# A change to a kernel

A Trainium2 kernel in Tile for eight cores. Each change is traced through the code before it is run; then its result is given, and at the end why.

## The inputs

From the reference program:

~~~python
kernel_name = 'mk_macaron_d1_jaxref_r4_fb561a'
~~~

The reference program's inputs, by name, type and shape, before any split over the cores:

~~~text
L0_attn_x: bfloat16 [8, 1024, 256]
L0_attn_w_qkv: bfloat16 [768, 256]
L0_attn_w_proj: bfloat16 [256, 256]
L0_attn_b_proj: bfloat16 [256]
L0_ffn_gate_w: bfloat16 [16, 256]
L0_ffn_gate_b: bfloat16 [16]
L0_ffn_We1: bfloat16 [16, 256, 128]
L0_ffn_be1: bfloat16 [16, 128]
L0_ffn_We2: bfloat16 [16, 128, 256]
L0_ffn_be2: bfloat16 [16, 256]
L0_ffn_We3: bfloat16 [16, 256, 128]
L0_ffn_be3: bfloat16 [16, 128]
L0_ffn_ws1: bfloat16 [256, 256]
L0_ffn_bs1: bfloat16 [256]
L0_ffn_ws2: bfloat16 [256, 256]
L0_ffn_bs2: bfloat16 [256]
L0_ffn_ws3: bfloat16 [256, 256]
L0_ffn_bs3: bfloat16 [256]
~~~

## The kernel

This version passes the check below.

~~~python
import concourse.bass as bass
import concourse.tile as tile
from concourse import mybir
from concourse.masks import make_identity
from concourse.kernels.custom_comms.mesh import tile_mesh_allgather_device
F32 = mybir.dt.float32
BF = mybir.dt.bfloat16
U32 = mybir.dt.uint32
ALU = mybir.AluOpType
ACTF = mybir.ActivationFunctionType
AX = mybir.AxisListType
P = 128
NT = 4
E = 16
C = 256
HT = NT * P
GROUPS = [list(range(8))]
def input_shard_spec():
    return {"L0_attn_x": (("core_a", "core_b"), "hbm", None)}
def flat(ap):
    return ap.rearrange("p a d -> p (a d)")
def kernel(tc, ins, outs):
    nc = tc.nc
    out = outs[0]
    x_in = ins["L0_attn_x"]
    from contextlib import ExitStack
    ORDER = mybir.DependencyInfo(mybir.DependencyClass.NoSync, mybir.DependencyReason.DATA)
    with ExitStack() as ctx:
        cst = ctx.enter_context(tc.tile_pool(name="cst", bufs=1))
        wk = ctx.enter_context(tc.tile_pool(name="wk", bufs=2))
        sm = ctx.enter_context(tc.tile_pool(name="sm", bufs=2))
        hp = ctx.enter_context(tc.tile_pool(name="hp", bufs=4))
        up = ctx.enter_context(tc.tile_pool(name="up", bufs=22))
        ps_h = ctx.enter_context(tc.tile_pool(name="ps_h", bufs=3, space=bass.MemoryType.PSUM))
        ps_g = ctx.enter_context(tc.tile_pool(name="ps_g", bufs=1, space=bass.MemoryType.PSUM))
        ps_y = ctx.enter_context(tc.tile_pool(name="ps_y", bufs=2, space=bass.MemoryType.PSUM))
        ps_m = ctx.enter_context(tc.tile_pool(name="ps_m", bufs=2, space=bass.MemoryType.PSUM))
        dr = ctx.enter_context(tc.tile_pool(name="dr", bufs=2, space=bass.MemoryType.DRAM))
        xv = x_in.rearrange("b (p j) d -> p b (j d)", j=NT)
        xb = cst.tile([P, 2, NT, C], BF, name="xb")
        nc.sync.dma_start(out=flat(xb[:, 0, :, :]), in_=xv[:, 0, :])
        gw_r = cst.tile([E, C], BF, name="gw_r")
        nc.scalar.dma_start(out=gw_r[:], in_=ins["L0_ffn_gate_w"][:, :])
        b_r = cst.tile([36, P], BF, name="b_r")
        nc.scalar.dma_start(out=b_r[0:16, :], in_=ins["L0_ffn_be1"][:, :])
        nc.scalar.dma_start(out=b_r[16:32, :], in_=ins["L0_ffn_be3"][:, :])
        nc.scalar.dma_start(out=b_r[32:34, :], in_=ins["L0_ffn_bs1"][:].rearrange("(m p) -> m p", m=2))
        nc.scalar.dma_start(out=b_r[34:36, :], in_=ins["L0_ffn_bs3"][:].rearrange("(m p) -> m p", m=2))
        gb = cst.tile([P, E], BF, name="gb")
        nc.scalar.dma_start(out=gb[:], in_=ins["L0_ffn_gate_b"][:].rearrange("(o e) -> o e", o=1).to_broadcast([P, E]))
        ws1 = cst.tile([P, 2, 256], BF, name="ws1")
        ws3 = cst.tile([P, 2, 256], BF, name="ws3")
        ws2 = cst.tile([P, 2, 256], BF, name="ws2")
        nc.sync.dma_start(out=ws1[:], in_=ins["L0_ffn_ws1"][:, :].rearrange("(p c) i -> p c i", c=2))
        nc.sync.dma_start(out=ws3[:], in_=ins["L0_ffn_ws3"][:, :].rearrange("(p c) i -> p c i", c=2))
        we1 = cst.tile([P, E, 2, P], BF, name="we1")
        we3 = cst.tile([P, E, 2, P], BF, name="we3")
        we2 = cst.tile([P, E, C], BF, name="we2")
        G = 4
        def load_h(g):
            sl = slice(g * G, (g + 1) * G)
            nc.sync.dma_start(
                out=we1[:, sl].rearrange("p e c i -> p e (c i)"),
                in_=ins["L0_ffn_We1"][sl].rearrange("e (p c) i -> p e (c i)", c=2),
            )
            nc.sync.dma_start(
                out=we3[:, sl].rearrange("p e c i -> p e (c i)"),
                in_=ins["L0_ffn_We3"][sl].rearrange("e (p c) i -> p e (c i)", c=2),
            )
        def load_y(g):
            sl = slice(g * G, (g + 1) * G)
            nc.sync.dma_start(out=we2[:, sl, :], in_=ins["L0_ffn_We2"][sl].rearrange("e p d -> p e d"))
        load_h(0)
        nc.sync.dma_start(out=flat(xb[:, 1, :, :]), in_=xv[:, 1, :])
        load_h(1)
        nc.sync.dma_start(out=ws2[:], in_=ins["L0_ffn_ws2"][:, :].rearrange("(m p) d -> p m d", m=2))
        load_y(0)
        load_h(2)
        load_y(1)
        load_h(3)
        load_y(2)
        load_y(3)
        be2r = cst.tile([64, C], BF, name="be2r")
        nc.scalar.dma_start(
            out=be2r[:],
            in_=ins["L0_ffn_be2"][:, :].rearrange("e (o d) -> e o d", o=1).to_broadcast([E, 4, C]),
        )
        bs2r = cst.tile([1, 2, C], BF, name="bs2r")
        nc.scalar.dma_start(out=bs2r[:], in_=ins["L0_ffn_bs2"][:].rearrange("(a o d) -> a o d", a=1, o=1).to_broadcast([1, 2, C]))
        bpr = cst.tile([1, 2, C], BF, name="bpr")
        nc.scalar.dma_start(out=bpr[:], in_=ins["L0_attn_b_proj"][:].rearrange("(a o d) -> a o d", a=1, o=1).to_broadcast([1, 2, C]))
        wq_r = cst.tile([P, 6, C], BF, name="wq_r")
        nc.sync.dma_start(out=wq_r[:], in_=ins["L0_attn_w_qkv"][:, :].rearrange("(o p) c -> p o c", p=P))
        wp_r = cst.tile([P, 2, C], BF, name="wp_r")
        nc.sync.dma_start(out=wp_r[:], in_=ins["L0_attn_w_proj"][:, :].rearrange("(o p) c -> p o c", p=P))
        eps_t = cst.tile([P, 2], F32, name="eps_t")
        nc.gpsimd.memset(eps_t[:], 1e-5)
        mhalf = cst.tile([P, 2], F32, name="mhalf")
        nc.gpsimd.memset(mhalf[:], -0.5)
        ident = cst.tile([P, P], BF, name="ident")
        make_identity(nc, ident[:])
        iota16 = cst.tile([P, E], F32, name="iota16")
        nc.gpsimd.iota(iota16[:], pattern=[[1, E]], base=0, channel_multiplier=0, allow_small_or_imprecise_dtypes=True)
        ones = cst.tile([1, P], BF, name="ones")
        nc.gpsimd.memset(ones[:], 1.0)
        vv = cst.tile([P, 2, NT, 2, 129], BF, name="vv")
        nc.gpsimd.memset(vv[:, :, :, :, 128:129].rearrange("p h j c o -> p (h j c) o"), 1.0)
        ltm = cst.tile([P, 4, 4], F32, name="ltm")
        nc.gpsimd.memset(ltm[:], 0.0)
        for g in range(1, 4):
            nc.gpsimd.memset(ltm[:, g, 0:g], 1e-30)
        warm = cst.tile([P, HT], BF, name="warm")
        nc.vector.memset(warm[:], 0.0)
        wps = ps_h.tile([P, HT], F32, tag="h", name="wps")
        for _ in range(10):
            nc.tensor.matmul(wps[:], lhsT=warm[:, 0:P], rhs=warm[:], start=True, stop=True)
        gwT = cst.tile([P, 2, E], BF, name="gwT")
        bT = cst.tile([P, 36], F32, name="bT")
        def small_weights():
            pt = ps_m.tile([P, 4, P], BF, tag="m", name="pt")
            for c in range(2):
                nc.tensor.transpose(pt[:, 0, c * E : (c + 1) * E], gw_r[:, c::2], ident[0:E, 0:E])
            nc.tensor.transpose(pt[:, 1, 0:36], b_r[:], ident[0:36, 0:36])
            nc.vector.tensor_copy(gwT[:], pt[:, 0, 0 : 2 * E].rearrange("p (c e) -> p c e", c=2))
            nc.vector.tensor_copy(bT[:], pt[:, 1, 0:36])
        be2m = cst.tile([64, 4, C], BF, name="be2m")
        bm = cst.tile([P, 8, 16], F32, name="bm")
        def late_constants():
            mask4 = cst.tile([64, 4], F32, name="mask4")
            nc.vector.tensor_reduce(
                mask4[:], ident[0:64, 0:64].rearrange("p (e j) -> p j e", j=4), axis=AX.X, op=ALU.add
            )
            for j in range(NT):
                nc.vector.tensor_scalar(be2m[:, j, :], be2r[:], mask4[:, j : j + 1], None, op0=ALU.mult)
            nc.vector.tensor_reduce(
                bm[:, :, 0:1], ident[:].rearrange("p (h e) -> p h e", e=16), axis=AX.X, op=ALU.add
            )
            nc.vector.tensor_copy(bm[:, :, 1:16], bm[:, :, 0:1].to_broadcast([P, 8, 15]))
        wqT = cst.tile([P, 2, 768], BF, name="wqT")
        wpT = cst.tile([P, 2, C], BF, name="wpT")
        def attn_weights():
            for c in range(2):
                for half in range(2):
                    pw = ps_m.tile([P, 4, P], BF, tag="m", name="pw")
                    for k in range(3):
                        nc.tensor.transpose(pw[:, k, :], wq_r[:, 3 * half + k, c::2], ident[:])
                    nc.scalar.copy(wqT[:, c, half * 384 : (half + 1) * 384], pw[:, 0:3, :].rearrange("p a b -> p (a b)"))
                pw = ps_m.tile([P, 4, P], BF, tag="m", name="pw")
                for k in range(2):
                    nc.tensor.transpose(pw[:, k, :], wp_r[:, k, c * P : (c + 1) * P], ident[:])
                nc.scalar.copy(wpT[:, c, :], pw[:, 0:2, :].rearrange("p a b -> p (a b)"))
        def layernorm(src):
            tT = wk.tile([P, 2, HT], BF, tag="hT", name="hT", bufs=4)
            for b in range(2):
                st = sm.tile([P, 2, 6], F32, tag="st", name="st", bufs=4)
                mv = sm.tile([P, 2, 2], F32, tag="mv", name="mv", bufs=4)
                ve = sm.tile([P, 2], F32, tag="ve", name="ve", bufs=4)
                rs = sm.tile([P, 2], F32, tag="rs", name="rs", bufs=4)
                hi = wk.tile([P, 2, C], BF, tag="hi", name="hi", bufs=4)
                for i in range(2):
                    nc.vector.bn_stats(st[:, i, :], src[:, 2 * b + i, :])
                    nc.vector.bn_aggr(mv[:, i, :], st[:, i, :])
                nc.gpsimd.tensor_tensor(ve[:], mv[:, :, 1], eps_t[:], op=ALU.add)
                nc.gpsimd.tensor_tensor(rs[:], ve[:], mhalf[:], op=ALU.pow)
                for i in range(2):
                    nc.vector.tensor_scalar(
                        hi[:, i, :], src[:, 2 * b + i, :], mv[:, i, 0:1], rs[:, i : i + 1], op0=ALU.subtract, op1=ALU.mult
                    )
                pp = ps_m.tile([P, 2, 2, P], BF, tag="m", name="pp")
                for i in range(2):
                    for c in range(2):
                        nc.tensor.transpose(pp[:, c, i, :], hi[:, i, c::2], ident[:])
                dst = tT[:, :, 2 * b * P : (2 * b + 2) * P]
                src_ps = pp[:].rearrange("p c i t -> p c (i t)")
                if b == 0:
                    nc.scalar.copy(dst, src_ps)
                else:
                    last = nc.vector.tensor_copy(dst, src_ps)
            return tT, last
        sh = [P, NT, E]
        def T(shape, name, dt=F32):
            return sm.tile(shape, dt, tag=name, name=name)
        def gate(hT):
            pg = ps_g.tile([P, NT, E], F32, tag="g", name="pg")
            for j in range(NT):
                for c in range(2):
                    nc.tensor.matmul(
                        pg[:, j, :], lhsT=hT[:, c, j * P : (j + 1) * P], rhs=gwT[:, c, :], start=(c == 0), stop=(c == 1)
                    )
            mx = T([P, NT, 1], "mx")
            nc.vector.tensor_reduce(mx[:], pg[:], axis=AX.X, op=ALU.max)
            lg = T(sh, "lg")
            nc.vector.tensor_tensor(lg[:], pg[:], mx[:].to_broadcast(sh), op=ALU.subtract)
            ex = T(sh, "ex")
            th = T(sh, "th")
            nc.scalar.activation(th[:], lg[:], ACTF.Tanh, scale=0.5)
            rd = T(sh, "rd")
            nc.vector.tensor_scalar(rd[:], th[:], -1.0, 1.0, op0=ALU.mult, op1=ALU.add)
            nc.vector.reciprocal(rd[:], rd[:])
            nc.vector.scalar_tensor_tensor(ex[:], th[:], 1.0, rd[:], op0=ALU.add, op1=ALU.mult)
            su = T([P, NT, 1], "su")
            nc.vector.tensor_reduce(su[:], ex[:], axis=AX.X, op=ALU.add)
            nc.vector.reciprocal(su[:], su[:])
            pr = T(sh, "pr")
            nc.vector.tensor_tensor(pr[:], ex[:], su[:].to_broadcast(sh), op=ALU.mult)
            sc = T(sh, "sc")
            nc.vector.tensor_tensor(
                sc[:], pr[:], gb[:].rearrange("p (o e) -> p o e", o=1).to_broadcast(sh), op=ALU.add
            )
            v = sc[:].rearrange("p j (q two) -> p (j q) two", two=2)
            m = T([P, NT * 4, 2], "m2")
            s = T([P, NT * 4, 2], "s2")
            nc.vector.tensor_tensor(flat(m[:]), v[:, :, 0], v[:, :, 1], op=ALU.max)
            nc.vector.tensor_tensor(flat(s[:]), v[:, :, 0], v[:, :, 1], op=ALU.add)
            gs = T([P, NT, 4], "gs")
            g2 = T([P, NT * 4], "g2")
            nc.vector.tensor_tensor(flat(gs[:]), m[:, :, 0], m[:, :, 1], op=ALU.add)
            nc.vector.tensor_tensor(g2[:], s[:, :, 0], s[:, :, 1], op=ALU.max)
            nc.vector.tensor_tensor(flat(gs[:]), flat(gs[:]), g2[:], op=ALU.max)
            sh4 = [P, NT, 4, 4]
            other = gs[:].rearrange("p j (o g) -> p j o g", o=1).to_broadcast(sh4)
            mine = gs[:].rearrange("p j (g o) -> p j g o", o=1).to_broadcast(sh4)
            gt = T(sh4, "gt")
            nc.vector.tensor_tensor(gt[:], mine, other, op=ALU.subtract)
            nc.vector.tensor_tensor(
                gt[:], gt[:], ltm[:].rearrange("p (o a) b -> p o a b", o=1).to_broadcast(sh4), op=ALU.is_lt
            )
            rk = T([P, NT, 4, 1], "rk")
            nc.vector.tensor_reduce(rk[:], gt[:], axis=AX.X, op=ALU.add)
            nc.vector.tensor_scalar(rk[:], rk[:], 1.5, -1e30, op0=ALU.is_gt, op1=ALU.mult)
            nc.vector.tensor_tensor(
                sc[:].rearrange("p j (g e) -> p j g e", g=4),
                sc[:].rearrange("p j (g e) -> p j g e", g=4),
                rk[:].to_broadcast(sh4),
                op=ALU.add,
            )
            v8 = T([P, NT, 8], "v8")
            i8 = T([P, NT, 8], "i8", U32)
            for j in range(NT):
                nc.vector.max_with_indices(v8[:, j, :], i8[:, j, :], sc[:, j, :])
            oh = T([P, 2, NT, E], "oh")
            nc.vector.tensor_tensor(
                oh[:],
                iota16[:].rearrange("p (a o e) -> p a o e", a=1, o=1).to_broadcast([P, 2, NT, E]),
                i8[:, :, 0:2].rearrange("p j (k o) -> p k j o", o=1).to_broadcast([P, 2, NT, E]),
                op=ALU.is_equal,
            )
            nc.vector.tensor_tensor(oh[:, 0, :, :], oh[:, 0, :, :], oh[:, 1, :, :], op=ALU.add)
            cm = T([P, E, NT], "cm", BF)
            nc.vector.tensor_tensor(cm[:].rearrange("p e j -> p j e"), oh[:, 0, :, :], pr[:], op=ALU.mult)
            pc = ps_g.tile([64, P], BF, tag="g", name="pc")
            nc.tensor.transpose(pc[:], flat(cm[:]), ident[:])
            cT = sm.tile([64, P], BF, tag="cT", name="cT", bufs=4)
            nc.vector.tensor_copy(cT[:], pc[:])
            cd = dr.tile([64, P], BF, tag="cd", name="cd")
            nc.sync.dma_start(out=cd[:], in_=cT[:])
            cb = wk.tile([P, E, HT], BF, tag="cb", name="cb")
            cdf = cd[:].rearrange("a b -> (a b)").rearrange("(o f) -> o f", o=1)
            for g in range(4):
                nc.sync.dma_start(
                    out=flat(cb[:, 4 * g : 4 * g + 4, :]),
                    in_=cdf[:, g * 4 * HT : (g + 1) * 4 * HT].to_broadcast([P, 4 * HT]),
                )
            return cT, cb
        EXCH = 7
        UNITS = [("s", 0), ("s", 1)] + [("e", e) for e in range(E)]
        def unit_u(n, hT, after=None):
            kind, e = UNITS[n]
            p1 = ps_h.tile([P, HT], F32, tag="h", name="p1")
            p3 = ps_h.tile([P, HT], F32, tag="h", name="p3")
            for c in range(2):
                w = we1[:, e, c, :] if kind == "e" else ws1[:, c, e * P : (e + 1) * P]
                nc.tensor.matmul(p1[:], lhsT=w, rhs=hT[:, c, :], start=(c == 0), stop=(c == 1))
            for c in range(2):
                w = we3[:, e, c, :] if kind == "e" else ws3[:, c, e * P : (e + 1) * P]
                nc.tensor.matmul(p3[:], lhsT=w, rhs=hT[:, c, :], start=(c == 0), stop=(c == 1))
            col = e if kind == "e" else 32 + e
            col3 = 16 + e if kind == "e" else 34 + e
            s = hp.tile([P, HT], BF, tag="s", name="s")
            nc.scalar.activation(s[:], p1[:], ACTF.Silu, bias=bT[:, col : col + 1])
            u = up.tile([P, HT], BF, tag="u", name="u")
            if n % 2 == 1:
                t3 = hp.tile([P, HT], BF, tag="t3", name="t3")
                nc.scalar.activation(t3[:], p3[:], ACTF.Identity, bias=bT[:, col3 : col3 + 1])
                i = nc.vector.tensor_tensor(u[:], t3[:], s[:], op=ALU.mult)
            else:
                i = nc.vector.scalar_tensor_tensor(u[:], p3[:], bT[:, col3 : col3 + 1], s[:], op0=ALU.add, op1=ALU.mult)
            if after is not None:
                tc.add_manual_dep(i.ins, after.ins.name, ORDER, reason="the exchanged sums come first")
            return u
        def unit_c(n, u, cb):
            kind, e = UNITS[n]
            if kind == "e":
                nc.vector.tensor_tensor(u[:], u[:], cb[:, e, :], op=ALU.mult)
        def w2(n):
            kind, e = UNITS[n]
            return we2[:, e, :] if kind == "e" else ws2[:, e, :]
        def experts(hT, cT, cb, after=None):
            py = []
            for b in range(2):
                t = ps_y.tile([P, 2, C], F32, tag="y", name="py")
                nc.tensor.matmul(
                    flat(t[:]), lhsT=ones[:], rhs=flat(bs2r[:]), start=True, stop=False, skip_group_check=True
                )
                py.append(t)
            for n in range(len(UNITS)):
                u = unit_u(n, hT, after if n >= EXCH else None)
                unit_c(n, u, cb)
                for j in range(NT):
                    nc.tensor.matmul(
                        py[j // 2][:, j % 2, :], lhsT=u[:, j * P : (j + 1) * P], rhs=w2(n), start=False, stop=False, skip_group_check=True
                    )
            for j in range(NT):
                nc.tensor.matmul(
                    py[j // 2][:, j % 2, :], lhsT=cT[:], rhs=be2m[:, j, :], start=False, stop=True, skip_group_check=True
                )
            return py
        def residual(dst, py, src, b):
            nc.vector.scalar_tensor_tensor(
                flat(dst[:, 2 * b : 2 * b + 2, :]), flat(py[:]), 0.5, flat(src[:, 2 * b : 2 * b + 2, :]), op0=ALU.mult, op1=ALU.add
            )
        pid = nc.vector.partition_id()
        pair = pid // 2
        eps = 1.1920928955078125e-07
        bmf = flat(bm[:])
        def attention(h, x2, x3):
            nT, _ = layernorm(x2)
            for j in range(NT):
                pk = ps_m.tile([P, 512], F32, tag="m", name="pk")
                for k in range(2):
                    nc.tensor.matmul(pk[:], lhsT=nT[:, k, j * P : (j + 1) * P], rhs=wqT[:, k, 256:768], start=(k == 0), stop=(k == 1))
                kk = hp.tile([P, 256], BF, tag="kk", name="kk")
                nc.scalar.activation(kk[:], pk[:, 0:256], ACTF.Relu)
                nc.vector.tensor_copy(vv[:, h, j, :, 0:128], pk[:, 256:512].rearrange("p (c d) -> p c d", c=2))
                if j == 0:
                    kks = []
                kks.append(kk)
            cs = sm.tile([P, 2, 17], F32, tag="cs", name="cs")
            for c in range(2):
                pcx = ps_m.tile([P, 129], F32, tag="m", name="pcx")
                for j in range(NT):
                    nc.tensor.matmul(
                        pcx[:], lhsT=kks[j][:, c * P : (c + 1) * P], rhs=vv[:, h, j, c, :], start=(j == 0), stop=(j == NT - 1)
                    )
                pm = sm.tile([P, 8, 16], F32, tag="pm", name="pm")
                nc.vector.tensor_tensor(flat(pm[:]), pcx[:, 0:128], bmf, op=ALU.mult)
                nc.vector.tensor_reduce(cs[:, c, 0:16], pm[:].rearrange("p h d -> p d h"), axis=AX.X, op=ALU.add)
                nc.vector.tensor_copy(cs[:, c, 16:17], pcx[:, 128:129])
            allc = cst.tile([P, 4, 68], F32, name=f"allc{h}")
            tile_mesh_allgather_device(tc, allc[:].rearrange("p q (r f) -> p (q r) f", r=2), flat(cs[:]), "R p f -> S p R f", replica_groups=GROUPS)
            qT = wk.tile([P, 2, HT], BF, tag="qT", name="qT")
            for c in range(2):
                pq = ps_m.tile([P, HT], F32, tag="m", name="pq")
                for k in range(2):
                    nc.tensor.matmul(pq[:], lhsT=wqT[:, k, c * P : (c + 1) * P], rhs=nT[:, k, :], start=(k == 0), stop=(k == 1))
                nc.scalar.activation(qT[:, c, :], pq[:], ACTF.Relu)
            ct = sm.tile([P, 2, 17], F32, tag="ct", name="ct")
            ct_ins = nc.vector.tensor_tensor(
                flat(ct[:]),
                allc[:, bass.ds(pair, 1), 0:34].rearrange("p o f -> p (o f)"),
                allc[:, bass.ds(pair, 1), 34:68].rearrange("p o f -> p (o f)"),
                op=ALU.add,
            )
            cx = wk.tile([P, 2, P], BF, tag="cx", name="cx")
            kx = wk.tile([P, 2, 8], BF, tag="kx", name="kx")
            for c in range(2):
                nc.vector.tensor_scalar(kx[:, c, :], bm[:, :, 0], ct[:, c, 16:17], None, op0=ALU.mult)
                nc.vector.tensor_tensor(
                    cx[:, c, :].rearrange("p (h d) -> p h d", d=16),
                    bm[:],
                    ct[:, c : c + 1, 0:16].to_broadcast([P, 8, 16]),
                    op=ALU.mult,
                )
            for b in range(2):
                pz = ps_m.tile([P, 2, 16], F32, tag="m", name="pz")
                po = ps_m.tile([P, 2, C], F32, tag="m", name="po")
                for i in range(2):
                    j = 2 * b + i
                    for c in range(2):
                        nc.tensor.matmul(
                            pz[:, i, c * 8 : c * 8 + 8], lhsT=qT[:, c, j * P : (j + 1) * P], rhs=kx[:, c, :], start=True, stop=True
                        )
                for i in range(2):
                    j = 2 * b + i
                    for c in range(2):
                        o_ins = nc.tensor.matmul(
                            po[:, i, c * P : (c + 1) * P], lhsT=qT[:, c, j * P : (j + 1) * P], rhs=cx[:, c, :], start=True, stop=True
                        )
                z = sm.tile([P, 32, 1], F32, tag="z", name="z")
                zf = flat(z[:])
                nc.vector.tensor_scalar(zf, flat(pz[:]), eps, None, op0=ALU.add)
                nc.vector.reciprocal(zf, zf)
                at = wk.tile([P, 2, C], BF, tag="at", name="at")
                nc.vector.tensor_tensor(
                    at[:].rearrange("p a (g d) -> p (a g) d", d=16),
                    po[:].rearrange("p a (g d) -> p (a g) d", d=16),
                    z[:].to_broadcast([P, 32, 16]),
                    op=ALU.mult,
                )
                pa = ps_m.tile([P, 2, 2, P], BF, tag="m", name="pa")
                for i in range(2):
                    for c in range(2):
                        nc.tensor.transpose(pa[:, c, i, :], at[:, i, c * P : (c + 1) * P], ident[:])
                aT = wk.tile([P, 2, 2, P], BF, tag="aT", name="aT")
                nc.scalar.copy(aT[:].rearrange("p c i t -> p (c i t)"), pa[:].rearrange("p c i t -> p (c i t)"))
                pp = ps_m.tile([P, 2, C], F32, tag="m", name="pp")
                nc.tensor.matmul(
                    flat(pp[:]), lhsT=ones[:], rhs=flat(bpr[:]), start=True, stop=False, skip_group_check=True
                )
                for i in range(2):
                    for c in range(2):
                        nc.tensor.matmul(
                            pp[:, i, :], lhsT=aT[:, c, i, :], rhs=wpT[:, c, :], start=False, stop=(c == 1), skip_group_check=True
                        )
                nc.vector.tensor_tensor(
                    flat(x3[:, 2 * b : 2 * b + 2, :]), flat(x2[:, 2 * b : 2 * b + 2, :]), flat(pp[:]), op=ALU.add
                )
            return ct_ins
        ov = out.rearrange("(q b) (h p j) d -> b h p q j d", b=2, h=2, j=NT)
        def send(b, j0, j1, xo):
            n = (j1 - j0) * C
            every = cst.tile([P, 4, 2, n], BF, name=f"every{b}{j0}")
            tile_mesh_allgather_device(
                tc, every[:].rearrange("p q h f -> p (q h) f"), xo, "R p f -> S p R f", replica_groups=GROUPS, stream=f"o{b}{j0}"
            )
            for h, eng in ((0, nc.sync), (1, nc.scalar)):
                if j1 - j0 == NT:
                    dst = ov[b, h].rearrange("p q j d -> p q (j d)")
                    src = every[:, :, h, :]
                else:
                    for j in range(j0, j1):
                        eng.dma_start(out=ov[b, h, :, :, j, :], in_=every[:, :, h, (j - j0) * C : (j - j0 + 1) * C])
                    continue
                eng.dma_start(out=dst, in_=src)
        small_weights()
        hT0, last = layernorm(xb[:, 0])
        cT0, cb0 = gate(hT0)
        with tc.issue_after(last.ins):
            late_constants()
            hT1, _ = layernorm(xb[:, 1])
            cT1, cb1 = gate(hT1)
            attn_weights()
        x2 = [cst.tile([P, NT, C], F32, name=f"x2_{h}") for h in range(2)]
        x3 = [cst.tile([P, NT, C], F32, name=f"x3_{h}") for h in range(2)]
        st1 = [(hT0, cT0, cb0), (hT1, cT1, cb1)]
        st2 = []
        ct_ins = None
        for h in range(2):
            py = experts(*st1[h], after=ct_ins)
            for b in range(2):
                residual(x2[h], py[b], xb[:, h], b)
            ct_ins = attention(h, x2[h], x3[h])
            hT, _ = layernorm(x3[h])
            st2.append((hT, *gate(hT)))
        py = experts(*st2[0], after=ct_ins)
        xo = wk.tile([P, NT, C], BF, tag="xo", name="xo0")
        for b in range(2):
            residual(xo, py[b], x3[0], b)
        send(0, 0, NT, flat(xo[:]))
        hT, cT, cb = st2[1]
        us = []
        for n in range(len(UNITS)):
            u = unit_u(n, hT)
            unit_c(n, u, cb)
            us.append(u)
        xo = wk.tile([P, NT, C], BF, tag="xo", name="xo1")
        for j in range(NT):
            t = ps_y.tile([P, C], F32, tag="y", name="pyl")
            nc.tensor.matmul(t[:], lhsT=ones[:], rhs=bs2r[:, 0, :], start=True, stop=False)
            for n in range(len(UNITS)):
                nc.tensor.matmul(t[:], lhsT=us[n][:, j * P : (j + 1) * P], rhs=w2(n), start=False, stop=False)
            nc.tensor.matmul(t[:], lhsT=cT[:], rhs=be2m[:, j, :], start=False, stop=True)
            nc.vector.scalar_tensor_tensor(xo[:, j, :], t[:], 0.5, x3[1][:, j, :], op0=ALU.mult, op1=ALU.add)
            send(1, j, j + 1, xo[:, j, :])
~~~

## The check

Each version is built for the chip and then run in the instruction-level simulator with its race detector on. The run must end, and the outputs must be finite and agree with the reference within bounds. A version can fail by a data race, a semaphore race, a deadlock, NaN or inf, wrong values, a read of memory that it has not written, or a refusal by the build. The simulator fills memory that was never written with NaN and refuses most reads of bytes that still belong to an earlier tile. Tile gives a tile its slot at its first write; tiles of one tag take their slots in the order in which the code first writes them, while other ready work may be reordered; a deadlock over slots is found when the kernel is built.

## Change 1, to the kernel above

~~~diff
--- before.py
+++ after.py
@@ -39,6 +39,9 @@
         xv = x_in.rearrange("b (p j) d -> p b (j d)", j=NT)
         xb = cst.tile([P, 2, NT, C], BF, name="xb")
         nc.sync.dma_start(out=flat(xb[:, 0, :, :]), in_=xv[:, 0, :])
+        act0 = cst.tile([P, 1], F32, name="act0")
+        nc.vector.memset(act0[:], 0.0)
+        nc.scalar.activation(act0[:], act0[:], ACTF.Silu)
         gw_r = cst.tile([E, C], BF, name="gw_r")
         nc.scalar.dma_start(out=gw_r[:], in_=ins["L0_ffn_gate_w"][:, :])
         b_r = cst.tile([36, P], BF, name="b_r")
@@ -46,6 +49,8 @@
         nc.scalar.dma_start(out=b_r[16:32, :], in_=ins["L0_ffn_be3"][:, :])
         nc.scalar.dma_start(out=b_r[32:34, :], in_=ins["L0_ffn_bs1"][:].rearrange("(m p) -> m p", m=2))
         nc.scalar.dma_start(out=b_r[34:36, :], in_=ins["L0_ffn_bs3"][:].rearrange("(m p) -> m p", m=2))
+        bs2r = cst.tile([1, 2, C], BF, name="bs2r")
+        nc.scalar.dma_start(out=bs2r[:], in_=ins["L0_ffn_bs2"][:].rearrange("(a o d) -> a o d", a=1, o=1).to_broadcast([1, 2, C]))
         gb = cst.tile([P, E], BF, name="gb")
         nc.scalar.dma_start(out=gb[:], in_=ins["L0_ffn_gate_b"][:].rearrange("(o e) -> o e", o=1).to_broadcast([P, E]))
         ws1 = cst.tile([P, 2, 256], BF, name="ws1")
@@ -85,8 +90,6 @@
             out=be2r[:],
             in_=ins["L0_ffn_be2"][:, :].rearrange("e (o d) -> e o d", o=1).to_broadcast([E, 4, C]),
         )
-        bs2r = cst.tile([1, 2, C], BF, name="bs2r")
-        nc.scalar.dma_start(out=bs2r[:], in_=ins["L0_ffn_bs2"][:].rearrange("(a o d) -> a o d", a=1, o=1).to_broadcast([1, 2, C]))
         bpr = cst.tile([1, 2, C], BF, name="bpr")
         nc.scalar.dma_start(out=bpr[:], in_=ins["L0_attn_b_proj"][:].rearrange("(a o d) -> a o d", a=1, o=1).to_broadcast([1, 2, C]))
         wq_r = cst.tile([P, 6, C], BF, name="wq_r")
@@ -252,15 +255,12 @@
             nc.tensor.transpose(pc[:], flat(cm[:]), ident[:])
             cT = sm.tile([64, P], BF, tag="cT", name="cT", bufs=4)
             nc.vector.tensor_copy(cT[:], pc[:])
-            cd = dr.tile([64, P], BF, tag="cd", name="cd")
-            nc.sync.dma_start(out=cd[:], in_=cT[:])
+            row = sm.tile([P, 4 * HT], BF, tag="row", name="row", bufs=1)
             cb = wk.tile([P, E, HT], BF, tag="cb", name="cb")
-            cdf = cd[:].rearrange("a b -> (a b)").rearrange("(o f) -> o f", o=1)
             for g in range(4):
-                nc.sync.dma_start(
-                    out=flat(cb[:, 4 * g : 4 * g + 4, :]),
-                    in_=cdf[:, g * 4 * HT : (g + 1) * 4 * HT].to_broadcast([P, 4 * HT]),
-                )
+                q = slice(32 * g, 32 * g + 1)
+                nc.sync.dma_start(out=row[q, :].rearrange("o (a b) -> (o a) b", a=16), in_=cT[16 * g : 16 * g + 16, :])
+                nc.gpsimd.partition_broadcast(flat(cb[:, 4 * g : 4 * g + 4, :]), row[q, :], channels=P)
             return cT, cb
         EXCH = 7
         UNITS = [("s", 0), ("s", 1)] + [("e", e) for e in range(E)]
~~~

### Trace

1. The hunks in the diff's order.
   - (a) Adds `act0`, a cst tile [P,1] F32, with a VectorE memset and a ScalarE Silu in place.
   - (b) Moves the `bs2r` tile and its DMA ahead of `gb` on the ScalarE queue.
   - (c) Deletes the old `bs2r` lines. Name, shape and source are unchanged.
   - (d) In `gate`, removes the DRAM tile `cd`, its store and the four broadcast loads. Adds `row` [P, 2048] BF (tag "row", bufs=1), four SBUF-to-SBUF DMAs from `cT` into partitions 0, 32, 64, 96 of `row`, and four GpSimd `partition_broadcast` instructions into `cb`.

2. `act0`. The write is `nc.vector.memset(act0[:], 0.0)` over all 128 rows and one column. The activation then reads those bytes and writes them back. Could ScalarE read before the memset lands? Tile tracks the read-after-write and inserts the wait. Silu of 0 is finite, and nothing later reads `act0`. The instruction leaves Silu's table active, and later activations that need another table get their own loads; the Trainium skill's ScalarE page on activation LUTs states that the compiler back end places a load before each activation that needs one. Closed by the memset line.

3. `bs2r`. Its first reader is the matmul in `experts`, with `rhs=flat(bs2r[:])`; the later reader is `bs2r[:, 0, :]` in the tail loop. Both still follow the DMA, and the name is bound in `kernel` before either closure runs. The neighbours on the ScalarE queue are independent constant loads. Both pieces [1,2,256] are filled by the broadcast source. No fault here.

4. Layout of the new path. `flat(cm[:])` has free index e*4+j, so the transpose puts expert e, token tile j in partition e*4+j of `cT`.
   - g=0: `cT[0:16, :]` holds experts 0 to 3. Row a, column b goes to `row[0, a*128+b]`.
   - g=2: `cT[32:48, :]` holds experts 8 to 11, into `row[64, ...]`.
   - g=3: `cT[48:64, :]` holds experts 12 to 15, into `row[96, ...]`.

   The destination `flat(cb[:, 4g:4g+4, :])` has index (e-4g)*512 + j*128 + t, which equals ((e-4g)*4+j)*128 + t, that is a*128+b. Count: 16*128 = 2048 = 4*HT. Coefficients therefore reach the same places as through `cd`, provided each access addresses what it names.

5. The DMA destination: `row[q, :].rearrange("o (a b) -> (o a) b", a=16)`. The view starts as one partition by 2048 elements, and merging the unit o with a gives a leading dim of 16 with step 128 elements. Is that a legal SBUF operand? The Trainium skill's DMA page warns that the DGE takes the partition from dim 0 and applies later steps inside the row. If the merged dim 0 were taken as a partition step, 128 elements is not a whole row of 2048, and the build or the addressing would go wrong. If the byte addresses come from offset plus steps, element (a,b) stays in partition 32g at a*128+b, inside the row, and nothing runs past its end. The view names no other partition, and `o` has size 1, so the merge itself is exact. How the builder lowers this view is not printed. This remains the first open risk; it does not by itself establish a failure.

6. The broadcast: `nc.gpsimd.partition_broadcast(flat(cb[...]), row[q, :], channels=P)`. Both operands are SBUF, so the PSUM ban on GpSimd does not apply, and both are BF. The input is [1,2048] and the output [128,2048]. Input starts are 0, 32, 64, 96, all quadrant starts. Could the instruction accept only partition 0, or need a library that nothing printed loads? The Trainium skill does not say for this instruction. It does give GpSimd the cross-partition links, and Q7 cores 0 and 1 reach across all partitions. A partition-0 restriction would give wrong coefficients or a refusal; no printed line shows one.

7. Uninitialised bytes. Only partitions 0, 32, 64 and 96 of `row` are written. The reads are `row[q, :]`, the same four, over the full 2048 elements. `cT` is fully written by `tensor_copy(cT[:], pc[:])` before the DMAs. In `cb`, the four trips write experts 0-3, 4-7, 8-11 and 12-15, covering what `cb[:, e, :]` reads in `unit_c`. No NaN source.

8. Ordering on `row` with one slot. Gate 0 does four DMAs and four broadcasts, and the release depends on all of them. Gate 1's first DMA needs that slot, so it waits on gate 0's broadcasts. Is there a cycle? Gate 0's broadcasts need `cb` slot 0, which is free, and the DMAs need only `cT`. Gate 1's broadcasts need `cb` slot 1, also free. Gate 2 (after attention 0) reuses `cb` slot 0, last read by the `unit_c` calls of `experts(*st1[0])`, which precede attention 0 as producers of `x2[0]`. Gate 3 reuses slot 1, read by `experts(*st1[1])`, finished before attention 1 can run. Hence every wait points backwards.

9. GpSimd's queue. It also carries layernorm's `ve` and `rs` operations. Could a broadcast parked there block a layernorm that its own release needs? Gate 2's broadcasts come after layernorm of `x3[0]`, which feeds them, and experts(1) needs `hT1`, `cT1` and `cb1`, written earlier. The exchange edge `after=ct_ins` holds only VectorE products from unit 7 on, behind attention 0's sum; that sum precedes gate 2. It holds no GpSimd work that `ct_ins` needs. No loop closes.

10. Cross-core Pool hazard. The Trainium skill's GPSIMD page warns that a Pool instruction reading partitions another core wrote in the preceding Pool instruction may see stale bytes. The broadcast's input is written by DMA, with a semaphore wait from Tile, and `cb` is read by VectorE behind a completion wait. The following broadcast writes a different column range of `cb` and reads a different partition. The hazard does not arise.

11. Space per partition, padded to 32 bytes.
    - cst: 103,328, made of weights, `xb` and small constants 52,000, `allc` 2,176, the `every` tiles 32,768, and `x2` with `x3` 16,384.
    - wk: 8,192 + 4,096 + 32,768 + 4,096 + 1,024 + 64 + 2,048 + 2,048 + 4,096 = 58,432.
    - hp 10,240; up 22*1,024 = 22,528.
    - sm: 9,984 before, plus `row` 4,096 = 14,080.

    The total is 208,608 against 208 KiB = 212,992, leaving 4,384. The printed tiles fit; storage inside the helper is unseen.

12. The removed block. `cd` went through DRAM with Tile's waits; those go with it, and no other line reads `cd`. Pool `dr` is left empty and is never asked for a tile. PSUM tags are untouched.

13. Weighing. Index arithmetic, coverage, slots and space close. The riskiest new access is the pair at steps 5 and 6, the merged view of one partition and the broadcast from partitions 32g; the closing lines are `q = slice(32 * g, 32 * g + 1)`, which makes o a unit and starts each read at a quadrant, and the 2048-element match. A failure would most likely be a refusal at the build, next wrong values from a broadcast that reads partition 0. The forecast leans to a pass, with moderate doubt.

Verdict before the run: it passes the check (chance of passing: 60 in 100).

### Result

The version was refused by the build.

~~~text
ValueError: I-319: neuron-cc cannot compile the DMA traced at kernel.py:298. Its destination access pattern on row_317 is [[128, 16], [1, 128]] ([step, count] in elements, after Bass reshaped it to match the other side), starting at element 0. Dim 0 has a step of 128, but dim 0 on SB visits partitions, which are 2048 elements apart in this tensor. To stay inside one partition, make that partition dim 0 with a count of 1 and put the steps in later dims, for example tile[p : p + 1, :].rearrange("o (a b) -> o a b", b=...). To visit several partitions, step a multiple of 2048 elements, or issue one DMA for each step of dim 0.
~~~

## Trying a fix

Step 5 left this fault open: the merge `(o a) b` puts 16 pieces with step 128 in dim 0 of `row_317`, where SBUF partitions lie 2048 elements apart, so the build refuses `[[128, 16], [1, 128]]`.

~~~diff
--- before.py
+++ after.py
@@ -260,5 +260,5 @@
             for g in range(4):
                 q = slice(32 * g, 32 * g + 1)
-                nc.sync.dma_start(out=row[q, :].rearrange("o (a b) -> (o a) b", a=16), in_=cT[16 * g : 16 * g + 16, :])
+                nc.sync.dma_start(out=row[q, :].rearrange("o (a b) -> o a b", a=16), in_=cT[16 * g : 16 * g + 16, :])
                 nc.gpsimd.partition_broadcast(flat(cb[:, 4 * g : 4 * g + 4, :]), row[q, :], channels=P)
             return cT, cb
~~~

The destination keeps the partition as dim 0 with count 1, and the 16 steps of 128 elements move to a later dim; element order still matches the 16 by 128 source. No bytes are added to the 208,608 of step 11. Two risks remain: the builder may not pair [1, 16, 128] with [16, 128], and `partition_broadcast` may refuse or misread starts at partitions 32, 64 and 96. A pass is somewhat more likely than not. Chance of passing: 60 in 100.

The patched version passed the check.

The run confirms that the build takes the view with the unit partition dim first beside a [16, 128] source, and that the broadcasts from partitions 32, 64 and 96 give the right values in the simulator; the patched version was not run on a chip. The patch cures the fault, adds no order and gives up no part of the change: the coefficients still skip DRAM. The code shows no second view to mend.

## Why change 1 failed

Dim 0 of a DMA's SBUF operand is the partition dim; a step inside one partition belongs in a later dim. The message states this, and the Trainium skill's DMA page supports its base: the DGE takes the partition from dim 0 only. Before the change, the loads from `cdf` into `flat(cb[:, 4 * g : 4 * g + 4, :])` kept the 128 partitions as dim 0.

On a chip. The build refuses this version, so no program exists and nothing reaches a chip.

The trace in hindsight. Step 5 derived "a leading dim of 16 with step 128 elements" and recalled that dim 0 gives the partition, but then excused the view: "If the byte addresses come from offset plus steps, element (a,b) stays in partition 32g". "The view names no other partition" is false, because a dim 0 of count 16 on SBUF names 16 partitions. Its own remark that "128 elements is not a whole row of 2048" decides the case on paper, once a flat reading is no second choice.

Step 13 then weighed a pass although it ranked a build refusal as the likeliest failure. It named `q = slice(32 * g, 32 * g + 1)`, "which makes o a unit", and the 2048-element match as closing the risk. Neither does, since `(o a)` merges that unit dim away.

The broadcast that step 6 doubted stands unchanged in the patched version, where the build and the simulator accept it. The total of 208,608 bytes in step 11 adds up, and the order and index claims of steps 4, 7 and 8 hold against the printed code.

To carry over. When a change reshapes one SBUF partition for a DMA, write out the resulting [step, count] of dim 0 and compare the step with the tile's row length. If dim 0 has a count above 1 and its steps stay inside one partition, as when a unit partition dim is merged with a free dim, the build refuses it.
